# A change to a kernel

A Trainium2 kernel in Tile. Each change is traced through the code before it is run; then its result is given, and at the end why.

## The inputs

The reference program's inputs, by name, type and shape:

~~~text
x: float32 [4, 384, 32, 32]
L0_conv_x_proj_weight: float32 [4, 44, 384]
L0_conv_dt_projs_weight: float32 [4, 384, 12]
L0_conv_dt_projs_bias: float32 [4, 384]
L0_conv_A_logs: float32 [1536, 16]
L0_conv_Ds: float32 [1536]
L0_conv_ln_weight: float32 [384]
L0_conv_ln_bias: float32 [384]
L0_ffn_gate_w: float32 [384, 4]
L0_ffn_gate_b: float32 [4]
L0_ffn_w1: float32 [4, 384, 1536]
L0_ffn_b1: float32 [4, 1536]
L0_ffn_w2: float32 [4, 1536, 384]
L0_ffn_b2: float32 [4, 384]
L1_conv_w_qkv: float32 [512, 384]
L1_conv_w_out: float32 [384, 512]
L1_conv_b_out: float32 [384]
L1_ffn_c_fc_1: float32 [1536, 32]
L1_ffn_c_fc_2: float32 [1, 12]
L1_ffn_c_proj_1: float32 [32, 1536]
L1_ffn_c_proj_2: float32 [12, 1]
~~~

## The kernel

This version passes the check below.

~~~python
from contextlib import ExitStack
import numpy as np
import concourse.bass as bass
import concourse.tile as tile
from concourse import mybir
from concourse.masks import make_identity
F32 = mybir.dt.float32
AF = mybir.ActivationFunctionType
ALU = mybir.AluOpType
AX = mybir.AxisListType
PSUM = bass.MemoryType.PSUM
DRAM = bass.MemoryType.DRAM
P = 128
B = 4
D = 384
DC = D // P
HW = 32
L = HW * HW
HF = 512
NH = L // HF
KG = 4
NS = 16
R = 12
XD = R + 2 * NS
NE = 4
TOP = 2
HID = 1536
FC = HID // P
HEADS = 8
HD = 64
INNER = HEADS * HD
MB = L // P
DB = 32
NB = D // DB
NJ = P // DB
NG = NS // NJ
KR = 32
KJ = D // KR
_COLS = [
    ("alog", KG * NB * NG),
    ("dtb", KG * DC),
    ("ds", KG * DC),
    ("lnw", DC),
    ("lnb", DC),
    ("b1", NE * FC),
    ("b2", NE * DC),
    ("bout", DC),
    ("c2", DC),
]
COL = {}
_at = 0
for _name, _n in _COLS:
    COL[_name] = (_at, _at + _n)
    _at += _n
NCOL = _at
def halves(i):
    return slice(i * HF, (i + 1) * HF)
class Body:
    def __init__(self, ctx, tc, a):
        self.tc, self.nc, self.a = tc, tc.nc, a
        nc = self.nc
        const = ctx.enter_context(tc.tile_pool(name="const", bufs=1))
        self.const = const
        self.cols = const.tile([P, NCOL], F32, tag="cols", name="cols")
        nc.scalar.dma_start(out=self.cols, in_=a["cols"])
        self.ident = const.tile([P, P], F32, tag="ident", name="ident")
        make_identity(nc, self.ident)
        self.ones = const.tile([P, P], F32, tag="ones", name="ones")
        nc.gpsimd.memset(self.ones, 1.0)
        self.eps5 = const.tile([P, 1], F32, tag="eps5", name="eps5")
        nc.gpsimd.memset(self.eps5, 1e-5)
        self.eps6 = const.tile([P, 1], F32, tag="eps6", name="eps6")
        nc.gpsimd.memset(self.eps6, 1e-6)
    def col(self, name, i):
        at = COL[name][0] + i
        return self.cols[:, at : at + 1]
    def layernorm(self, src, dst, eps, psum, ptag, work):
        nc = self.nc
        for i in range(NH):
            sl = halves(i)
            mean = psum.tile([P, HF], F32, tag=ptag, name="ln_mean")
            for c in range(DC):
                nc.tensor.matmul(mean, self.ones, src[:, c, sl], start=(c == 0), stop=(c == DC - 1))
            for c in range(DC):
                nc.vector.scalar_tensor_tensor(
                    dst[:, c, sl], mean, -1.0 / D, src[:, c, sl], op0=ALU.mult, op1=ALU.add
                )
            sq = work.tile([P, DC, HF], F32, tag="ln_sq", name="ln_sq", bufs=1)
            nc.scalar.activation(sq, dst[:, :, sl], AF.Square)
            var = psum.tile([P, HF], F32, tag=ptag, name="ln_var")
            for c in range(DC):
                nc.tensor.matmul(var, self.ones, sq[:, c, :], start=(c == 0), stop=(c == DC - 1))
            std = work.tile([P, HF], F32, tag="ln_std", name="ln_std", bufs=1)
            nc.scalar.activation(std, var, AF.Sqrt, bias=eps, scale=1.0 / D)
            nc.vector.reciprocal(std, std)
            for c in range(DC):
                nc.vector.tensor_mul(dst[:, c, sl], dst[:, c, sl], std)
    def scan_layer(self, x1):
        nc, tc, a = self.nc, self.tc, self.a
        with ExitStack() as ctx:
            wp = ctx.enter_context(tc.tile_pool(name="s_w", bufs=1))
            work = ctx.enter_context(tc.tile_pool(name="s_work", bufs=2))
            dram = ctx.enter_context(tc.tile_pool(name="s_dram", bufs=2, space=DRAM))
            accp = ctx.enter_context(tc.tile_pool(name="s_acc", bufs=1, space=PSUM))
            dap = ctx.enter_context(tc.tile_pool(name="s_da", bufs=2, space=PSUM))
            psum = ctx.enter_context(tc.tile_pool(name="s_ps", bufs=2, space=PSUM))
            wx = wp.tile([P, DC, KG, XD], F32, tag="wx", name="wx")
            nc.scalar.dma_start(out=wx, in_=a["wx"].rearrange("(c p) k m -> p c k m", p=P))
            wdt = wp.tile([R, KG, D], F32, tag="wdt", name="wdt")
            nc.scalar.dma_start(out=wdt, in_=a["wdt"])
            nega = wp.tile([P, KG * NB * NG], F32, tag="nega", name="nega")
            lo, hi = COL["alog"]
            nc.scalar.activation(nega, self.cols[:, lo:hi], AF.Exp)
            nc.vector.tensor_scalar_mul(nega, nega, -1.0)
            dsum = wp.tile([P, DC], F32, tag="dsum", name="dsum")
            lo, hi = COL["ds"]
            nc.vector.tensor_reduce(
                dsum, self.cols[:, lo:hi].rearrange("p (k c) -> p c k", k=KG), AX.X, ALU.add
            )
            sel = wp.tile([P, DB], F32, tag="sel", name="sel")
            nc.vector.tensor_reduce(
                sel, self.ident.rearrange("p (n d) -> p d n", d=DB), AX.X, ALU.add
            )
            for b in range(B):
                x = work.tile([P, DC, L], F32, tag="x", name="x")
                nc.sync.dma_start(out=x, in_=a["x"][b].rearrange("(c p) l -> p c l", p=P))
                u = work.tile([P, DC, L], F32, tag="u", name="u", bufs=1)
                y = work.tile([P, DC, L], F32, tag="y", name="y", bufs=1)
                self.layernorm(x, u, self.eps6, psum, "ps", work)
                nc.scalar.preload_act_table_set("natural_log_exp_and_others")
                for k in range(KG):
                    bcs, dd = self.project(k, u, wx, wdt, work, dram, psum)
                    for c in range(DC):
                        acc = accp.tile([P, L], F32, tag="acc", name="acc")
                        for j in range(NJ):
                            self.block(k, c, j, bcs, dd, nega, sel, acc, work, dap)
                        if k == 0:
                            nc.vector.scalar_tensor_tensor(
                                y[:, c, :], u[:, c, :], dsum[:, c : c + 1], acc,
                                op0=ALU.mult, op1=ALU.add,
                            )
                        elif k % 2 == 0:
                            nc.vector.tensor_add(y[:, c, :], y[:, c, :], acc)
                        else:
                            yv = y[:, c, :].rearrange("p (h w) -> p h w", h=HW)
                            nc.vector.tensor_add(
                                yv, yv, acc.rearrange("p (w h) -> p h w", w=HW)
                            )
                self.layernorm(y, y, self.eps5, psum, "ps", work)
                for c in range(DC):
                    nc.scalar.activation(
                        y[:, c, :], y[:, c, :], AF.Gelu,
                        bias=self.col("lnb", c), scale=self.col("lnw", c),
                    )
                    nc.gpsimd.tensor_add(x[:, c, :], x[:, c, :], y[:, c, :])
                nc.sync.dma_start(out=x1[b].rearrange("(c p) l -> p c l", p=P), in_=x)
    def project(self, k, u, wx, wdt, work, dram, psum):
        nc = self.nc
        by_cols = k % 2 == 1
        def cols(ap):
            return ap.rearrange("p (h w) -> p w h", h=HW) if by_cols else ap
        def split(ap):
            return ap.rearrange("p (w h) -> p w h", h=HW) if by_cols else ap
        def part(ap, i):
            return ap[:, i * (HW // NH) : (i + 1) * (HW // NH), :] if by_cols else ap[:, halves(i)]
        xd = work.tile([XD, L], F32, tag="xd", name="xd")
        for i in range(NH):
            ps = psum.tile([P, HF], F32, tag="ps", name="xd_ps")
            for c in range(DC):
                nc.tensor.matmul(
                    split(ps[:XD, :]), wx[:, c, k, :], part(cols(u[:, c, :]), i),
                    start=(c == 0), stop=(c == DC - 1),
                )
            nc.scalar.copy(xd[:, halves(i)], ps[:XD, :])
        rows = dram.tile([2 * NS, L], F32, tag="rows", name="rows")
        nc.sync.dma_start(out=rows, in_=xd[R:XD, :])
        bcs = work.tile([P, 2, NG, L], F32, tag="bcs", name="bcs")
        view = rows.rearrange("(t g n) l -> n t g l", t=2, g=NG)
        for n in range(NJ):
            for t in range(2):
                nc.sync.dma_start(
                    out=bcs[n * DB : (n + 1) * DB, t, :, :],
                    in_=view[n, t].partition_broadcast(DB),
                )
        dd = dram.tile([2, D, L], F32, tag="dd", name="dd")
        for c in range(DC):
            d = work.tile([P, L], F32, tag="dt", name="dt")
            mag = work.tile([P, L], F32, tag="sp_e", name="sp_e", bufs=1)
            for i in range(NH):
                ps = psum.tile([P, HF], F32, tag="ps", name="dt_ps")
                nc.tensor.matmul(
                    ps, wdt[:, k, c * P : (c + 1) * P], xd[:R, halves(i)], start=True, stop=True
                )
                bias = self.col("dtb", k * DC + c)
                nc.scalar.activation(mag[:, halves(i)], ps, AF.Abs, bias=bias)
                nc.scalar.activation(d[:, halves(i)], ps, AF.Relu, bias=bias)
            one_e = work.tile([P, L], F32, tag="sp_w", name="sp_w", bufs=1)
            lnw = work.tile([P, L], F32, tag="sp_ln", name="sp_ln", bufs=1)
            nc.scalar.activation(mag, mag, AF.Exp, scale=-1.0)
            nc.scalar.activation(one_e, mag, AF.Identity, bias=1.0)
            nc.scalar.activation(lnw, one_e, AF.Ln)
            nc.vector.scalar_tensor_tensor(
                mag, one_e, 1.0, mag, op0=ALU.subtract, op1=ALU.subtract
            )
            nc.vector.tensor_sub(lnw, lnw, mag)
            nc.vector.tensor_add(d, d, lnw)
            du = work.tile([P, L], F32, tag="du", name="du")
            nc.vector.tensor_mul(split(du), split(d), cols(u[:, c, :]))
            nc.sync.dma_start(out=dd[0, c * P : (c + 1) * P, :], in_=d)
            nc.sync.dma_start(out=dd[1, c * P : (c + 1) * P, :], in_=du)
        return bcs, dd
    def block(self, k, c, j, bcs, dd, nega, sel, acc, work, dap):
        nc = self.nc
        at = c * NJ + j
        dtr = work.tile([P, 2, L], F32, tag="dtr", name="dtr", bufs=3)
        for n in range(NJ):
            nc.sync.dma_start(
                out=dtr[n * DB : (n + 1) * DB, :, :],
                in_=dd[:, at * DB : (at + 1) * DB, :].rearrange("t p l -> p t l"),
            )
        def run(ap):
            return ap[:, ::-1] if k >= 2 else ap
        for g in range(NG):
            col = (k * NB + at) * NG + g
            da = dap.tile([P, L], F32, tag="da", name="da")
            nc.scalar.activation(da, dtr[:, 0, :], AF.Exp, scale=nega[:, col : col + 1])
            bx = work.tile([P, L], F32, tag="bx", name="bx", bufs=4)
            nc.gpsimd.tensor_mul(bx, dtr[:, 1, :], bcs[:, 0, g, :])
            if col % 3 == 2:
                nc.vector.tensor_tensor_scan(run(bx), run(da), run(bx), 0.0, ALU.mult, ALU.add)
                nc.gpsimd.tensor_mul(bx, bx, bcs[:, 1, g, :])
            else:
                nc.vector.tensor_tensor_scan(run(da), run(da), run(bx), 0.0, ALU.mult, ALU.add)
                nc.vector.tensor_mul(bx, da, bcs[:, 1, g, :])
            for i in range(NH):
                nc.tensor.matmul(
                    acc[j * DB : (j + 1) * DB, halves(i)], sel, bx[:, halves(i)],
                    start=(g == 0), stop=(g == NG - 1),
                )
    def moe_layer(self, x1):
        nc, tc, a = self.nc, self.tc, self.a
        nt = B * MB
        with ExitStack() as ctx:
            wp = ctx.enter_context(tc.tile_pool(name="m_w", bufs=1))
            big = ctx.enter_context(tc.tile_pool(name="m_big", bufs=2))
            def load(e):
                w1 = big.tile([P, DC, HID], F32, tag="w1", name="w1")
                nc.sync.dma_start(out=w1, in_=a["w1"][e].rearrange("(c p) f -> p c f", p=P))
                w2 = big.tile([P, FC, D], F32, tag="w2", name="w2")
                nc.scalar.dma_start(out=w2, in_=a["w2"][e].rearrange("(f p) d -> p f d", p=P))
                return w1, w2
            loaded = load(0)
            for b in range(B):
                nc.sync.dma_start(out=self.x[b], in_=x1[b].rearrange("(c p) l -> p c l", p=P))
            wg = wp.tile([P, DC, NE], F32, tag="wg", name="wg")
            nc.sync.dma_start(out=wg, in_=a["wg"].rearrange("(c p) e -> p c e", p=P))
            bg = wp.tile([P, NE], F32, tag="bg", name="bg")
            nc.sync.dma_start(out=bg, in_=a["bg"].partition_broadcast(P))
            pick = wp.tile([NE, NE, P], F32, tag="pick", name="pick")
            nc.vector.tensor_copy(
                pick, self.ident[:NE, :NE].unsqueeze(2).to_broadcast([NE, NE, P])
            )
            xn = []
            gate_rows = wp.tile([NE, B * L], F32, tag="gate_rows", name="gate_rows")
            with (
                tc.tile_pool(name="m_ps0", bufs=2, space=PSUM) as psum,
                tc.tile_pool(name="m_ln", bufs=1) as ln_work,
            ):
                sc = wp.tile([P, nt, NE], F32, tag="sc", name="sc")
                for b in range(B):
                    xb = wp.tile([P, DC, L], F32, tag=f"xn{b}", name=f"xn{b}")
                    self.layernorm(self.x[b], xb, self.eps5, psum, "ps", ln_work)
                    xn.append(xb)
                    ps = psum.tile([P, MB, NE], F32, tag="sc_ps", name="sc_ps")
                    for m in range(MB):
                        for c in range(DC):
                            nc.tensor.matmul(
                                ps[:, m, :], xb[:, c, m * P : (m + 1) * P], wg[:, c, :],
                                start=(c == 0), stop=(c == DC - 1),
                            )
                    nc.vector.tensor_add(
                        sc[:, b * MB : (b + 1) * MB, :], ps,
                        bg.unsqueeze(1).to_broadcast([P, MB, NE]),
                    )
                self.gates(sc, wp)
                for g in range(B * L // HF):
                    ps = psum.tile([NE, HF], F32, tag="ps", name="gt_ps")
                    for m in range(HF // P):
                        nc.tensor.transpose(
                            ps[:, m * P : (m + 1) * P], sc[:, g * (HF // P) + m, :], self.ident
                        )
                    nc.vector.tensor_copy(gate_rows[:, halves(g)], ps)
            work = ctx.enter_context(tc.tile_pool(name="m_work", bufs=2))
            psum = ctx.enter_context(tc.tile_pool(name="m_ps", bufs=2, space=PSUM))
            for e in range(NE):
                w1, w2 = loaded
                if e + 1 < NE:
                    loaded = load(e + 1)
                for g in range(B * L // HF):
                    b, sl = g // NH, halves(g % NH)
                    gps = psum.tile([P, HF], F32, tag="h", name="gate_ps")
                    nc.tensor.matmul(gps, pick[:, e, :], gate_rows[:, halves(g)], start=True, stop=True)
                    gate = work.tile([P, HF], F32, tag="gate", name="gate")
                    nc.scalar.copy(gate, gps)
                    out = [psum.tile([P, HF], F32, tag=f"y{c}", name=f"y{c}") for c in range(DC)]
                    def hidden(f):
                        ps = psum.tile([P, HF], F32, tag="h", name="h_ps")
                        for c in range(DC):
                            nc.tensor.matmul(
                                ps, w1[:, c, f * P : (f + 1) * P], xn[b][:, c, sl],
                                start=(c == 0), stop=(c == DC - 1),
                            )
                        hs = work.tile([P, HF], F32, tag="hs", name="hs", bufs=4)
                        nc.scalar.activation(hs, ps, AF.Gelu, bias=self.col("b1", e * FC + f))
                        return hs
                    ahead = hidden(0)
                    for f in range(FC):
                        hs = ahead
                        if f + 1 < FC:
                            ahead = hidden(f + 1)
                        for c in range(DC):
                            nc.tensor.matmul(
                                out[c], w2[:, f, c * P : (c + 1) * P], hs,
                                start=(f == 0), stop=(f == FC - 1),
                            )
                    for c in range(DC):
                        t = work.tile([P, HF], F32, tag="t", name="t")
                        nc.vector.scalar_tensor_tensor(
                            t, out[c], self.col("b2", e * DC + c), gate, op0=ALU.add, op1=ALU.mult
                        )
                        nc.gpsimd.tensor_add(self.x[b][:, c, sl], self.x[b][:, c, sl], t)
    def gates(self, sc, pool):
        nc = self.nc
        nt = sc.shape[1]
        def over(v):
            return v.unsqueeze(2).to_broadcast([P, nt, NE])
        red = pool.tile([P, nt], F32, tag="g_red", name="g_red")
        nc.vector.tensor_reduce(red, sc, AX.X, ALU.max)
        nc.vector.tensor_sub(sc, sc, over(red))
        nc.scalar.activation(sc, sc, AF.Exp)
        nc.vector.tensor_reduce(red, sc, AX.X, ALU.add)
        nc.vector.reciprocal(red, red)
        nc.vector.tensor_mul(sc, sc, over(red))
        rank = pool.tile([P, nt, NE], F32, tag="g_rank", name="g_rank")
        cmp = pool.tile([P, nt], F32, tag="g_cmp", name="g_cmp")
        nc.vector.memset(rank, 0.0)
        for e in range(NE):
            for o in range(NE):
                if o != e:
                    op = ALU.is_ge if o < e else ALU.is_gt
                    nc.vector.tensor_tensor(cmp, sc[:, :, o], sc[:, :, e], op=op)
                    nc.vector.tensor_add(rank[:, :, e], rank[:, :, e], cmp)
        nc.vector.scalar_tensor_tensor(sc, rank, float(TOP), sc, op0=ALU.is_lt, op1=ALU.mult)
        nc.vector.tensor_reduce(red, sc, AX.X, ALU.add)
        nc.vector.tensor_scalar_add(red, red, 1e-9)
        nc.vector.reciprocal(red, red)
        nc.vector.tensor_mul(sc, sc, over(red))
    def attention_layer(self):
        nc, tc, a = self.nc, self.tc, self.a
        with ExitStack() as ctx:
            wp = ctx.enter_context(tc.tile_pool(name="a_w", bufs=1))
            work = ctx.enter_context(tc.tile_pool(name="a_work", bufs=2))
            psum = ctx.enter_context(tc.tile_pool(name="a_ps", bufs=2, space=PSUM))
            wqkv = wp.tile([P, DC, INNER], F32, tag="wqkv", name="wqkv")
            nc.sync.dma_start(out=wqkv, in_=a["wqkv"].rearrange("(c p) e -> p c e", p=P))
            wout = wp.tile([P, INNER // P, D], F32, tag="wout", name="wout")
            nc.sync.dma_start(out=wout, in_=a["wout"].rearrange("(t p) d -> p t d", p=P))
            fc1 = wp.tile([KR, HID], F32, tag="fc1", name="fc1")
            nc.scalar.dma_start(out=fc1, in_=a["fc1"])
            pj1 = wp.tile([P, FC, KR], F32, tag="pj1", name="pj1")
            nc.scalar.dma_start(out=pj1, in_=a["pj1"].rearrange("(f p) r -> p f r", p=P))
            fc2 = wp.tile([P, DC, KR], F32, tag="fc2", name="fc2")
            nc.scalar.dma_start(out=fc2, in_=a["eye1"].rearrange("(c p) r -> p c r", p=P))
            for c in range(DC):
                nc.vector.tensor_scalar_mul(fc2[:, c, :], fc2[:, c, :], self.col("c2", c))
            pj2 = wp.tile([KR, KR, KJ], F32, tag="pj2", name="pj2")
            nc.scalar.dma_start(out=pj2, in_=a["eye2"].rearrange("r (q j) -> r q j", j=KJ))
            pj2v = wp.tile([KR, KJ], F32, tag="pj2v", name="pj2v")
            nc.scalar.dma_start(out=pj2v, in_=a["pj2"].partition_broadcast(KR))
            nc.vector.tensor_mul(pj2, pj2, pj2v.unsqueeze(1).to_broadcast([KR, KR, KJ]))
            pj2 = pj2.rearrange("r q j -> r (q j)")
            vt = wp.tile([P, MB, HEADS // 2, 2, P], F32, tag="vt", name="vt")
            nc.gpsimd.memset(vt[:, :, :, 0, HD:], 1.0)
            nc.gpsimd.memset(vt[:, :, :, 1, :HD], 1.0)
            def normed(b, eps):
                xn = work.tile([P, DC, L], F32, tag="xn", name="xn")
                self.layernorm(self.x[b], xn, eps, psum, "p", work)
                return xn
            for b in range(B):
                att = self.attention(normed(b, self.eps6), wqkv, vt, work, psum)
                for c in range(DC):
                    for i in range(NH):
                        ps = psum.tile([P, HF], F32, tag="p", name="o_ps")
                        for t in range(INNER // P):
                            nc.tensor.matmul(
                                ps, wout[:, t, c * P : (c + 1) * P], att[:, t, halves(i)],
                                start=(t == 0), stop=(t == INNER // P - 1),
                            )
                        xs = self.x[b][:, c, halves(i)]
                        nc.vector.scalar_tensor_tensor(
                            xs, ps, self.col("bout", c), xs, op0=ALU.add, op1=ALU.add
                        )
                self.ffn(b, normed(b, self.eps5), fc1, fc2, pj1, pj2, work, psum)
                nc.sync.dma_start(
                    out=a["out"][b].rearrange("(c p) l -> p c l", p=P), in_=self.x[b]
                )
    def attention(self, xn, wqkv, vt, work, psum):
        nc = self.nc
        for m in range(MB):
            ps = psum.tile([P, HEADS // 2, 2, HD], F32, tag="p", name="v_ps")
            for c in range(DC):
                nc.tensor.matmul(
                    ps, xn[:, c, m * P : (m + 1) * P], wqkv[:, c, :],
                    start=(c == 0), stop=(c == DC - 1),
                )
            nc.scalar.copy(vt[:, m, :, 0, :HD], ps[:, :, 0, :])
            nc.vector.tensor_copy(vt[:, m, :, 1, HD:], ps[:, :, 1, :])
        def project(t):
            wk = [work.tile([HD + 1, L], F32, tag="wk", name="wk", bufs=3) for _ in range(2)]
            wq = [work.tile([HD + 1, L], F32, tag="wq", name="wq", bufs=3) for _ in range(2)]
            for o in range(2):
                nc.gpsimd.memset(wk[o][HD:, :], 1.0)
            for i in range(NH):
                ps = psum.tile([P, HF], F32, tag="p", name="w_ps")
                for c in range(DC):
                    nc.tensor.matmul(
                        ps, wqkv[:, c, t * P : (t + 1) * P], xn[:, c, halves(i)],
                        start=(c == 0), stop=(c == DC - 1),
                    )
                for o in range(2):
                    rows = ps[o * HD : (o + 1) * HD, :]
                    nc.vector.tensor_copy(wk[o][:HD, halves(i)], rows)
                    nc.scalar.mul(wq[o][:HD, halves(i)], rows, HD**-0.5)
            return list(zip(wk, wq))
        def maxima(wk, wq):
            neg = work.tile([P, MB], F32, tag="neg", name="neg")
            for j in range(MB):
                ps = psum.tile([P, L], F32, tag="s", name="max_ps")
                for i in range(NH):
                    nc.tensor.matmul(
                        ps[:, halves(i)], wq[:HD, j * P : (j + 1) * P], wk[:HD, halves(i)],
                        start=True, stop=True,
                    )
                nc.vector.tensor_reduce(neg[:, j : j + 1], ps, AX.X, ALU.max, negate=True)
            for i in range(NH):
                ps = psum.tile([P, HF], F32, tag="p", name="row_ps")
                for j in range(HF // P):
                    at = i * (HF // P) + j
                    nc.tensor.matmul(
                        ps[:1, j * P : (j + 1) * P], neg[:, at : at + 1], self.ident,
                        start=True, stop=True,
                    )
                nc.scalar.copy(wq[HD:, halves(i)], ps[:1, :])
        att = work.tile([P, HEADS // 2, L], F32, tag="att", name="att", bufs=1)
        def weigh(h, wk, wq):
            out = psum.tile([P, L], F32, tag="o", name="o_acc", bufs=1)
            def weights(j):
                ps = psum.tile([P, L], F32, tag="s", name="s_ps")
                for i in range(NH):
                    nc.tensor.matmul(
                        ps[:, halves(i)], wk[:, j * P : (j + 1) * P], wq[:, halves(i)],
                        start=True, stop=True,
                    )
                ex = work.tile([P, L], F32, tag="ex", name="ex", bufs=3)
                nc.scalar.activation(ex, ps, AF.Exp)
                return ex
            ahead = weights(0)
            for j in range(MB):
                ex = ahead
                if j + 1 < MB:
                    ahead = weights(j + 1)
                for i in range(NH):
                    nc.tensor.matmul(
                        out[:, halves(i)], vt[:, j, h // 2, h % 2, :], ex[:, halves(i)],
                        start=(j == 0), stop=(j == MB - 1),
                    )
            own = slice(0, HD) if h % 2 == 0 else slice(HD, P)
            sums = slice(HD, P) if h % 2 == 0 else slice(0, HD)
            inv = work.tile([P, L], F32, tag="inv", name="inv")
            nc.vector.reciprocal(inv[own, :], out[sums, :])
            nc.vector.tensor_mul(att[own, h // 2, :], out[own, :], inv[own, :])
        pending = None
        for t in range(HEADS // 2):
            for o, (wk, wq) in enumerate(project(t)):
                maxima(wk, wq)
                if pending is not None:
                    weigh(*pending)
                pending = (2 * t + o, wk, wq)
        weigh(*pending)
        return att
    def ffn(self, b, xn, fc1, fc2, pj1, pj2, work, psum):
        nc = self.nc
        z = work.tile([KR, L], F32, tag="z", name="z")
        for i in range(NH):
            ps = psum.tile([P, HF], F32, tag="p", name="z_ps")
            for c in range(DC):
                nc.tensor.matmul(
                    ps[:KR, :], fc2[:, c, :], xn[:, c, halves(i)], start=(c == 0), stop=(c == DC - 1)
                )
            nc.vector.tensor_copy(z[:, halves(i)], ps[:KR, :])
        out = psum.tile([P, L], F32, tag="o", name="f_acc", bufs=1)
        def hidden(f):
            ps = psum.tile([P, L], F32, tag="s", name="h_ps")
            for i in range(NH):
                nc.tensor.matmul(
                    ps[:, halves(i)], fc1[:, f * P : (f + 1) * P], z[:, halves(i)],
                    start=True, stop=True,
                )
            hs = work.tile([P, L], F32, tag="ex", name="hs", bufs=3)
            nc.scalar.activation(hs, ps, AF.Gelu)
            return hs
        ahead = hidden(0)
        for f in range(FC):
            hs = ahead
            if f + 1 < FC:
                ahead = hidden(f + 1)
            for i in range(NH):
                nc.tensor.matmul(
                    out[:KR, halves(i)], pj1[:, f, :], hs[:, halves(i)],
                    start=(f == 0), stop=(f == FC - 1),
                )
        y = work.tile([KR, L], F32, tag="z", name="fy")
        nc.vector.tensor_copy(y, out[:KR, :])
        for c in range(DC):
            for i in range(NH):
                ps = psum.tile([P, HF], F32, tag="p", name="fo_ps")
                nc.tensor.matmul(
                    ps, pj2[:, c * P : (c + 1) * P], y[:, halves(i)], start=True, stop=True
                )
                xs = self.x[b][:, c, halves(i)]
                nc.vector.tensor_add(xs, xs, ps)
def build(nc, a):
    with tile.TileContext(nc) as tc, ExitStack() as ctx:
        body = Body(ctx, tc, a)
        dram = ctx.enter_context(tc.tile_pool(name="x1", bufs=1, space=DRAM))
        x1 = [dram.tile([D, L], F32, tag=f"x1_{b}", name=f"x1_{b}") for b in range(B)]
        body.scan_layer(x1)
        xp = ctx.enter_context(tc.tile_pool(name="xp", bufs=1))
        body.x = [xp.tile([P, DC, L], F32, tag=f"x{b}", name=f"x{b}") for b in range(B)]
        body.moe_layer(x1)
        body.attention_layer()
def layouts(inputs):
    i = {k: np.asarray(v) for k, v in inputs.items()}
    def vec(v, lead):
        return np.moveaxis(v.reshape(*lead, P, -1), len(lead), 0).reshape(P, -1)
    packed = {
        "alog": np.ascontiguousarray(
            i["L0_conv_A_logs"].reshape(KG, NB, DB, NG, NJ).transpose(4, 2, 0, 1, 3)
        ).reshape(P, -1),
        "dtb": vec(i["L0_conv_dt_projs_bias"], (KG, DC)),
        "ds": vec(i["L0_conv_Ds"], (KG, DC)),
        "lnw": vec(i["L0_conv_ln_weight"], (DC,)),
        "lnb": vec(i["L0_conv_ln_bias"], (DC,)),
        "b1": vec(i["L0_ffn_b1"], (NE, FC)),
        "b2": vec(i["L0_ffn_b2"], (NE, DC)),
        "bout": vec(i["L1_conv_b_out"], (DC,)),
        "c2": vec(np.tile(i["L1_ffn_c_fc_2"].reshape(-1), KR), (DC,)),
    }
    eye = np.repeat(np.eye(KR, dtype=np.float32), KJ, axis=0)
    arrays = {
        "x": i["x"].reshape(B, D, L),
        "cols": np.concatenate([packed[n] for n, _ in _COLS], axis=1),
        "wx": i["L0_conv_x_proj_weight"].transpose(2, 0, 1),
        "wdt": i["L0_conv_dt_projs_weight"].transpose(2, 0, 1),
        "wg": i["L0_ffn_gate_w"],
        "bg": i["L0_ffn_gate_b"],
        "w1": i["L0_ffn_w1"],
        "w2": i["L0_ffn_w2"],
        "wqkv": i["L1_conv_w_qkv"].T,
        "wout": i["L1_conv_w_out"].T,
        "fc1": i["L1_ffn_c_fc_1"].T,
        "pj1": i["L1_ffn_c_proj_1"].T,
        "pj2": i["L1_ffn_c_proj_2"].reshape(-1),
        "eye1": eye,
        "eye2": eye.T,
    }
    return {k: np.ascontiguousarray(v) for k, v in arrays.items()}
def kernel(**inputs):
    import concourse.bacc as bacc
    from concourse.bass_utils import run_bass_kernel_spmd
    arrays = layouts(inputs)
    nc = bacc.Bacc("TRN2", target_bir_lowering=False, num_devices=1)
    a = {
        k: nc.dram_tensor(f"in_{k}", v.shape, mybir.dt.from_np(v.dtype), kind="ExternalInput").ap()
        for k, v in arrays.items()
    }
    a["out"] = nc.dram_tensor("out_0", (B, D, L), F32, kind="ExternalOutput").ap()
    build(nc, a)
    r = run_bass_kernel_spmd(nc, [{f"in_{k}": v for k, v in arrays.items()}], core_ids=[0])
    return r.results[0]["out_0"].reshape(B, D, HW, HW)
~~~

## The check

Each version is built for the chip and then run in the instruction-level simulator with its race detector on. The run must end, and the outputs must be finite and agree with the reference within bounds. A version can fail by a data race, a semaphore race, a deadlock, NaN or inf, wrong values, a read of memory that it has not written, or a refusal by the build. The simulator fills memory that was never written with NaN and refuses most reads of bytes that still belong to an earlier tile. Tile gives a tile its slot at its first write; tiles of one tag take their slots in the order in which the code first writes them, while other ready work may be reordered; a deadlock over slots is found when the kernel is built.

## Change 1, to the kernel above

~~~diff
--- before.py
+++ after.py
@@ -28,6 +28,7 @@
 FC = HID // P
 HEADS = 8
 HD = 64
+LIMIT = 1e30
 INNER = HEADS * HD
 MB = L // P
 DB = 32
@@ -357,6 +358,7 @@
         nc.vector.tensor_mul(sc, sc, over(red))
     def attention_layer(self):
         nc, tc, a = self.nc, self.tc, self.a
+        flag = self.const.tile([1, 1], mybir.dt.int32, tag="flag", name="flag")
         with ExitStack() as ctx:
             wp = ctx.enter_context(tc.tile_pool(name="a_w", bufs=1))
             work = ctx.enter_context(tc.tile_pool(name="a_work", bufs=2))
@@ -365,46 +367,231 @@
             nc.sync.dma_start(out=wqkv, in_=a["wqkv"].rearrange("(c p) e -> p c e", p=P))
             wout = wp.tile([P, INNER // P, D], F32, tag="wout", name="wout")
             nc.sync.dma_start(out=wout, in_=a["wout"].rearrange("(t p) d -> p t d", p=P))
-            fc1 = wp.tile([KR, HID], F32, tag="fc1", name="fc1")
-            nc.scalar.dma_start(out=fc1, in_=a["fc1"])
-            pj1 = wp.tile([P, FC, KR], F32, tag="pj1", name="pj1")
-            nc.scalar.dma_start(out=pj1, in_=a["pj1"].rearrange("(f p) r -> p f r", p=P))
-            fc2 = wp.tile([P, DC, KR], F32, tag="fc2", name="fc2")
-            nc.scalar.dma_start(out=fc2, in_=a["eye1"].rearrange("(c p) r -> p c r", p=P))
-            for c in range(DC):
-                nc.vector.tensor_scalar_mul(fc2[:, c, :], fc2[:, c, :], self.col("c2", c))
-            pj2 = wp.tile([KR, KR, KJ], F32, tag="pj2", name="pj2")
-            nc.scalar.dma_start(out=pj2, in_=a["eye2"].rearrange("r (q j) -> r q j", j=KJ))
-            pj2v = wp.tile([KR, KJ], F32, tag="pj2v", name="pj2v")
-            nc.scalar.dma_start(out=pj2v, in_=a["pj2"].partition_broadcast(KR))
-            nc.vector.tensor_mul(pj2, pj2, pj2v.unsqueeze(1).to_broadcast([KR, KR, KJ]))
-            pj2 = pj2.rearrange("r q j -> r (q j)")
-            vt = wp.tile([P, MB, HEADS // 2, 2, P], F32, tag="vt", name="vt")
-            nc.gpsimd.memset(vt[:, :, :, 0, HD:], 1.0)
-            nc.gpsimd.memset(vt[:, :, :, 1, :HD], 1.0)
+            fc1, fc2, pj1, pj2 = self.ffn_weights(wp)
+            spread = wp.tile([2 * MB, MB, 2, HD], F32, tag="spread", name="spread")
+            nc.vector.tensor_copy(
+                spread.rearrange("k m o d -> k (m o) d"),
+                self.ident[: 2 * MB, : 2 * MB].unsqueeze(2).to_broadcast([2 * MB, 2 * MB, HD]),
+            )
+            sums = wp.tile([P, B, HEADS // 2, MB * 2, NH], F32, tag="sums", name="sums")
             def normed(b, eps):
                 xn = work.tile([P, DC, L], F32, tag="xn", name="xn")
                 self.layernorm(self.x[b], xn, eps, psum, "p", work)
                 return xn
             for b in range(B):
-                att = self.attention(normed(b, self.eps6), wqkv, vt, work, psum)
-                for c in range(DC):
-                    for i in range(NH):
-                        ps = psum.tile([P, HF], F32, tag="p", name="o_ps")
-                        for t in range(INNER // P):
-                            nc.tensor.matmul(
-                                ps, wout[:, t, c * P : (c + 1) * P], att[:, t, halves(i)],
-                                start=(t == 0), stop=(t == INNER // P - 1),
-                            )
-                        xs = self.x[b][:, c, halves(i)]
-                        nc.vector.scalar_tensor_tensor(
-                            xs, ps, self.col("bout", c), xs, op0=ALU.add, op1=ALU.add
-                        )
+                nc.sync.dma_start(
+                    out=self.x2[b].rearrange("(c p) l -> p c l", p=P), in_=self.x[b]
+                )
+                att = self.attention(normed(b, self.eps6), wqkv, spread, sums[:, b], work, psum)
+                self.project_out(b, att, wout, psum)
                 self.ffn(b, normed(b, self.eps5), fc1, fc2, pj1, pj2, work, psum)
                 nc.sync.dma_start(
                     out=a["out"][b].rearrange("(c p) l -> p c l", p=P), in_=self.x[b]
                 )
-    def attention(self, xn, wqkv, vt, work, psum):
+            top = wp.tile([P, 1], F32, tag="top", name="top")
+            nc.vector.tensor_reduce(top, sums.rearrange("p b t m i -> p (b t m i)"), AX.X, ALU.max)
+            ps = psum.tile([P, HF], F32, tag="p", name="top_ps")
+            nc.tensor.matmul(ps[:1, :P], top, self.ident, start=True, stop=True)
+            nc.vector.tensor_reduce(top[:1, :], ps[:1, :P], AX.X, ALU.max)
+            nc.vector.tensor_scalar(flag, top[:1, :], LIMIT, None, op0=ALU.is_gt)
+        return flag
+    def ffn_weights(self, wp):
+        nc, a = self.nc, self.a
+        fc1 = wp.tile([P, HID], F32, tag="fc1", name="fc1")
+        pj2 = wp.tile([P, KR, KJ], F32, tag="pj2", name="pj2")
+        pj2v = wp.tile([P, KJ], F32, tag="pj2v", name="pj2v")
+        for r in range(P // KR):
+            rows = slice(r * KR, (r + 1) * KR)
+            nc.scalar.dma_start(out=fc1[rows, :], in_=a["fc1"])
+            nc.scalar.dma_start(
+                out=pj2[rows], in_=a["eye2"].rearrange("r (q j) -> r q j", j=KJ)
+            )
+        nc.scalar.dma_start(out=pj2v, in_=a["pj2"].partition_broadcast(P))
+        nc.vector.tensor_mul(pj2, pj2, pj2v.unsqueeze(1).to_broadcast([P, KR, KJ]))
+        pj2 = pj2.rearrange("r q j -> r (q j)")
+        pj1 = wp.tile([P, FC, KR], F32, tag="pj1", name="pj1")
+        nc.scalar.dma_start(out=pj1, in_=a["pj1"].rearrange("(f p) r -> p f r", p=P))
+        eye1 = wp.tile([P, DC, KR], F32, tag="eye1", name="eye1")
+        nc.scalar.dma_start(out=eye1, in_=a["eye1"].rearrange("(c p) r -> p c r", p=P))
+        fc2 = wp.tile([P, DC, P // KR, KR], F32, tag="fc2", name="fc2")
+        for c in range(DC):
+            for r in range(P // KR):
+                nc.vector.tensor_scalar_mul(fc2[:, c, r, :], eye1[:, c, :], self.col("c2", c))
+        return fc1, fc2, pj1, pj2
+    def project_out(self, b, att, wout, psum):
+        nc = self.nc
+        for c in range(DC):
+            for i in range(NH):
+                ps = psum.tile([P, HF], F32, tag="p", name="o_ps")
+                for t in range(INNER // P):
+                    nc.tensor.matmul(
+                        ps, wout[:, t, c * P : (c + 1) * P], att[:, t, halves(i)],
+                        start=(t == 0), stop=(t == INNER // P - 1),
+                    )
+                xs = self.x[b][:, c, halves(i)]
+                nc.vector.scalar_tensor_tensor(
+                    xs, ps, self.col("bout", c), xs, op0=ALU.add, op1=ALU.add
+                )
+    def attention(self, xn, wqkv, spread, sums, work, psum):
+        nc = self.nc
+        vt = work.tile([P, MB, INNER], F32, tag="vt", name="vt", bufs=1)
+        for m in range(MB):
+            ps = psum.tile([P, HF], F32, tag="p", name="v_ps")
+            for c in range(DC):
+                nc.tensor.matmul(
+                    ps, xn[:, c, m * P : (m + 1) * P], wqkv[:, c, :],
+                    start=(c == 0), stop=(c == DC - 1),
+                )
+            nc.vector.tensor_copy(vt[:, m, :], ps)
+        def project(t):
+            w = work.tile([P, L], F32, tag="w", name="w")
+            for i in range(NH):
+                ps = psum.tile([P, HF], F32, tag="p", name="w_ps")
+                for c in range(DC):
+                    nc.tensor.matmul(
+                        ps, wqkv[:, c, t * P : (t + 1) * P], xn[:, c, halves(i)],
+                        start=(c == 0), stop=(c == DC - 1),
+                    )
+                nc.vector.tensor_copy(w[:, halves(i)], ps)
+            return w
+        att = work.tile([P, HEADS // 2, L], F32, tag="att", name="att", bufs=1)
+        def scores(t, w, j):
+            ex = work.tile([P, 2, L], F32, tag="ex", name="ex", bufs=3)
+            for i in range(NH):
+                ps = psum.tile([P, 2, HF], F32, tag="s", name="s_ps")
+                for o in range(2):
+                    rows = slice(o * HD, (o + 1) * HD)
+                    nc.tensor.matmul(
+                        ps[:, o, :], w[rows, j * P : (j + 1) * P], w[rows, halves(i)],
+                        start=True, stop=True,
+                    )
+                for o in range(2):
+                    nc.scalar.activation(
+                        ex[:, o, halves(i)], ps[:, o, :], AF.Exp, scale=HD**-0.5,
+                        accum_out=sums[:, t, 2 * j + o, i : i + 1],
+                    )
+            return ex
+        def outputs(t, j, ex, out):
+            for i in range(NH):
+                for o in range(2):
+                    cols = slice(o * HD, (o + 1) * HD)
+                    nc.tensor.matmul(
+                        out[cols, halves(i)], vt[:, j, (2 * t + o) * HD : (2 * t + o + 1) * HD],
+                        ex[:, o, halves(i)], start=(j == 0), stop=(j == MB - 1),
+                    )
+        def divide(t):
+            inv = work.tile([P, 2 * MB], F32, tag="inv", name="inv")
+            nc.vector.tensor_add(inv, sums[:, t, :, 0], sums[:, t, :, 1])
+            nc.vector.reciprocal(inv, inv)
+            ps = psum.tile([P, HF], F32, tag="p", name="inv_ps")
+            nc.tensor.matmul(ps[: 2 * MB, :P], inv, self.ident, start=True, stop=True)
+            rows = work.tile([2 * MB, P], F32, tag="inv_rows", name="inv_rows")
+            nc.vector.tensor_copy(rows, ps[: 2 * MB, :P])
+            for i in range(NH):
+                ps = psum.tile([P, HF], F32, tag="p", name="bc_ps")
+                for j in range(HF // P):
+                    m = i * (HF // P) + j
+                    nc.tensor.matmul(
+                        ps[:, j * P : (j + 1) * P], spread[:, m, :, :].rearrange("k o d -> k (o d)"),
+                        rows, start=True, stop=True,
+                    )
+                nc.vector.tensor_mul(att[:, t, halves(i)], att[:, t, halves(i)], ps)
+        w = project(0)
+        ahead = scores(0, w, 0)
+        for t in range(HEADS // 2):
+            out = psum.tile([P, L], F32, tag="o", name="o_acc", bufs=1)
+            for j in range(MB):
+                ex = ahead
+                if j == 0 and t + 1 < HEADS // 2:
+                    following = project(t + 1)
+                if j + 1 < MB:
+                    ahead = scores(t, w, j + 1)
+                elif t + 1 < HEADS // 2:
+                    w = following
+                    ahead = scores(t + 1, w, 0)
+                outputs(t, j, ex, out)
+            nc.vector.tensor_copy(att[:, t, :], out)
+            divide(t)
+        return att
+    def ffn(self, b, xn, fc1, fc2, pj1, pj2, work, psum):
+        nc = self.nc
+        z = work.tile([P, L], F32, tag="z", name="z")
+        for i in range(NH):
+            ps = psum.tile([P, HF], F32, tag="p", name="z_ps")
+            for c in range(DC):
+                nc.tensor.matmul(
+                    ps, fc2[:, c].rearrange("p r k -> p (r k)"), xn[:, c, halves(i)],
+                    start=(c == 0), stop=(c == DC - 1),
+                )
+            nc.vector.tensor_copy(z[:, halves(i)], ps)
+        out = psum.tile([P, L], F32, tag="o", name="f_acc", bufs=1)
+        nq = P // KR
+        def hidden(q, i):
+            both = []
+            for h in range(nq // 2):
+                ps = psum.tile([P, 2, HF], F32, tag="s", name="h_ps")
+                for o in range(2):
+                    r = 2 * h + o
+                    rows = slice(r * KR, (r + 1) * KR)
+                    f = q * nq + r
+                    nc.tensor.matmul(
+                        ps[:, o, :], fc1[rows, f * P : (f + 1) * P], z[rows, halves(i)],
+                        start=True, stop=True,
+                    )
+                hs = work.tile([P, 2, HF], F32, tag="hs", name="hs", bufs=4)
+                nc.scalar.activation(hs, ps, AF.Gelu)
+                both.append(hs)
+            return both
+        steps = [(q, i) for i in range(NH) for q in range(FC // nq)]
+        ahead = hidden(*steps[0])
+        for n, (q, i) in enumerate(steps):
+            both = ahead
+            if n + 1 < len(steps):
+                ahead = hidden(*steps[n + 1])
+            for r in range(nq):
+                nc.tensor.matmul(
+                    out[r * KR : (r + 1) * KR, halves(i)], pj1[:, q * nq + r, :],
+                    both[r // 2][:, r % 2, :], start=(q == 0), stop=(q == FC // nq - 1),
+                )
+        y = work.tile([P, L], F32, tag="z", name="fy")
+        nc.vector.tensor_copy(y, out)
+        for c in range(DC):
+            for i in range(NH):
+                ps = psum.tile([P, HF], F32, tag="p", name="fo_ps")
+                nc.tensor.matmul(
+                    ps, pj2[:, c * P : (c + 1) * P], y[:, halves(i)], start=True, stop=True
+                )
+                xs = self.x[b][:, c, halves(i)]
+                nc.vector.tensor_add(xs, xs, ps)
+    def attention_layer_exact(self):
+        nc, tc, a = self.nc, self.tc, self.a
+        with ExitStack() as ctx:
+            wp = ctx.enter_context(tc.tile_pool(name="e_w", bufs=1))
+            work = ctx.enter_context(tc.tile_pool(name="e_work", bufs=2))
+            psum = ctx.enter_context(tc.tile_pool(name="e_ps", bufs=2, space=PSUM))
+            wqkv = wp.tile([P, DC, INNER], F32, tag="wqkv", name="wqkv")
+            nc.sync.dma_start(out=wqkv, in_=a["wqkv"].rearrange("(c p) e -> p c e", p=P))
+            wout = wp.tile([P, INNER // P, D], F32, tag="wout", name="wout")
+            nc.sync.dma_start(out=wout, in_=a["wout"].rearrange("(t p) d -> p t d", p=P))
+            fc1, fc2, pj1, pj2 = self.ffn_weights(wp)
+            vt = wp.tile([P, MB, HEADS // 2, 2, P], F32, tag="vt", name="vt")
+            nc.gpsimd.memset(vt[:, :, :, 0, HD:], 1.0)
+            nc.gpsimd.memset(vt[:, :, :, 1, :HD], 1.0)
+            def normed(b, eps):
+                xn = work.tile([P, DC, L], F32, tag="xn", name="xn", bufs=1)
+                self.layernorm(self.x[b], xn, eps, psum, "p", work)
+                return xn
+            for b in range(B):
+                nc.sync.dma_start(
+                    out=self.x[b], in_=self.x2[b].rearrange("(c p) l -> p c l", p=P)
+                )
+                att = self.attention_exact(normed(b, self.eps6), wqkv, vt, work, psum)
+                self.project_out(b, att, wout, psum)
+                self.ffn(b, normed(b, self.eps5), fc1, fc2, pj1, pj2, work, psum)
+                nc.sync.dma_start(
+                    out=a["out"][b].rearrange("(c p) l -> p c l", p=P), in_=self.x[b]
+                )
+    def attention_exact(self, xn, wqkv, vt, work, psum):
         nc = self.nc
         for m in range(MB):
             ps = psum.tile([P, HEADS // 2, 2, HD], F32, tag="p", name="v_ps")
@@ -476,7 +663,7 @@
                     )
             own = slice(0, HD) if h % 2 == 0 else slice(HD, P)
             sums = slice(HD, P) if h % 2 == 0 else slice(0, HD)
-            inv = work.tile([P, L], F32, tag="inv", name="inv")
+            inv = work.tile([P, L], F32, tag="inv", name="inv", bufs=1)
             nc.vector.reciprocal(inv[own, :], out[sums, :])
             nc.vector.tensor_mul(att[own, h // 2, :], out[own, :], inv[own, :])
         pending = None
@@ -488,47 +675,6 @@
                 pending = (2 * t + o, wk, wq)
         weigh(*pending)
         return att
-    def ffn(self, b, xn, fc1, fc2, pj1, pj2, work, psum):
-        nc = self.nc
-        z = work.tile([KR, L], F32, tag="z", name="z")
-        for i in range(NH):
-            ps = psum.tile([P, HF], F32, tag="p", name="z_ps")
-            for c in range(DC):
-                nc.tensor.matmul(
-                    ps[:KR, :], fc2[:, c, :], xn[:, c, halves(i)], start=(c == 0), stop=(c == DC - 1)
-                )
-            nc.vector.tensor_copy(z[:, halves(i)], ps[:KR, :])
-        out = psum.tile([P, L], F32, tag="o", name="f_acc", bufs=1)
-        def hidden(f):
-            ps = psum.tile([P, L], F32, tag="s", name="h_ps")
-            for i in range(NH):
-                nc.tensor.matmul(
-                    ps[:, halves(i)], fc1[:, f * P : (f + 1) * P], z[:, halves(i)],
-                    start=True, stop=True,
-                )
-            hs = work.tile([P, L], F32, tag="ex", name="hs", bufs=3)
-            nc.scalar.activation(hs, ps, AF.Gelu)
-            return hs
-        ahead = hidden(0)
-        for f in range(FC):
-            hs = ahead
-            if f + 1 < FC:
-                ahead = hidden(f + 1)
-            for i in range(NH):
-                nc.tensor.matmul(
-                    out[:KR, halves(i)], pj1[:, f, :], hs[:, halves(i)],
-                    start=(f == 0), stop=(f == FC - 1),
-                )
-        y = work.tile([KR, L], F32, tag="z", name="fy")
-        nc.vector.tensor_copy(y, out[:KR, :])
-        for c in range(DC):
-            for i in range(NH):
-                ps = psum.tile([P, HF], F32, tag="p", name="fo_ps")
-                nc.tensor.matmul(
-                    ps, pj2[:, c * P : (c + 1) * P], y[:, halves(i)], start=True, stop=True
-                )
-                xs = self.x[b][:, c, halves(i)]
-                nc.vector.tensor_add(xs, xs, ps)
 def build(nc, a):
     with tile.TileContext(nc) as tc, ExitStack() as ctx:
         body = Body(ctx, tc, a)
@@ -538,7 +684,11 @@
         xp = ctx.enter_context(tc.tile_pool(name="xp", bufs=1))
         body.x = [xp.tile([P, DC, L], F32, tag=f"x{b}", name=f"x{b}") for b in range(B)]
         body.moe_layer(x1)
-        body.attention_layer()
+        body.x2 = [dram.tile([D, L], F32, tag=f"x2_{b}", name=f"x2_{b}") for b in range(B)]
+        flag = body.attention_layer()
+        over = nc.values_load(flag[0:1, 0:1], min_val=0, max_val=1)
+        with tc.If(over > 0):
+            body.attention_layer_exact()
 def layouts(inputs):
     i = {k: np.asarray(v) for k, v in inputs.items()}
     def vec(v, lead):
~~~

### Trace

1. Diff inventory.
   - `LIMIT` is new. `flag` is an int32 `[1, 1]` tile in `const`.
   - `attention_layer` gets `ffn_weights`, `spread`, `sums`, a DMA of `x` to `x2`, and a closing reduction to `flag`.
   - `ffn_weights` replicates `fc1`, `fc2` and `pj2` over four 32-row blocks. `project_out` is the old loop moved.
   - `attention` has no maximum, uses one projection `w`, takes sums by `accum_out`, and divides late. `ffn` uses row and column tiles.
   - The old path becomes `attention_layer_exact`, with `xn` and `inv` at `bufs=1`.
   - `build` adds `x2`, `values_load` and `tc.If`.

2. PSUM space.
   - In `a_ps`, tag `p` is 2 x 1 bank, `s` `[P, 2, HF]` is 2 x 2 banks and `o` is 1 x 2 banks: 8 of 8.
   - `e_ps` has the same tags and widths (`max_ps`, `s_ps` and the `h_ps` of `ffn` are 4 KiB), so 8 again. The two pools are never open together.

3. SBUF space, padding rows to 32 B.
   - `const`: 1152+512+512+32+32, now +32 for `flag` = 2272.
   - `a_w`: 6144x3+1536+64+1536+384+1536+4096+2048+32 = 29664.
   - `a_work`: xn 24576, ln 8192, vt 16384, w 8192, att 16384, ex 24576, inv 128, inv_rows 1024, z 8192, hs 16384 = 124032.
   - With `xp` 49152 the fast layer totals 205120, against 224-16 KiB = 212992.

4. The exact layer is tighter.
   - `e_w`: 6144x2+11200+32768 = 56256.
   - `e_work`: 12288+8192+12288+12288+64+16384+12288+4096+8192+16384 = 102464.
   - Adding `xp` and `const` gives 210144, which leaves 2848 bytes.
   - The scan phase: `s_work` 200704, `s_w` 9184, `const` 2272 = 212160. Only the 32 bytes of `flag` are new there, and 832 remain.
   - The MoE phase goes from 210464 to 210496. No phase crosses 212992.

5. Does omitting separate sums over keys give the wrong denominator? `ex` rows are keys `j*P+p` and its columns are queries. `accum_out=sums[:, t, 2 * j + o, i : i + 1]` therefore sums over queries. Both matmul operands are slices of the same `w`, so the score matrix is symmetric. The row sum of key n equals the column sum of query n. The old code also filled `wk` and `wq` from one `ps`.

6. The division for t=0.
   - `inv` is `[128, 16]`, and `inv.T @ ident` is `[16, 128]`.
   - `spread[k, m, o, d]` is `ident[k, 2m+o]`, so the matmul of `spread[:, m]` (16 x 128) with `rows` puts `rows[2m+o, p]` at partition `o*64+d`, column p.
   - `att` holds head `2t+o` at the same partitions. For i=1, j=3, m=7 uses k=14 and 15, the last rows. Values agree.

7. Are `sums` read before being written? Each b, t runs j=0..7, o and i, so all 32 columns of that t are written before `divide(t)`. The four batches cover the whole tile before `top` reads it. An ACTIVATE gives an accumulator output, and these columns are its destination, each named once.

8. Row tiles. In `scores`, o=0 uses rows 0-63 and o=1 uses rows 64-127. Their outputs `ps[:, 0, :]` and `ps[:, 1, :]` are 2 KiB apart, so they lie in different banks. In `hidden`, r=0..3 takes row groups 0, 32, 64, 96 into four banks over two `s` tiles. The Trainium skill's PSUM page forbids different row tiles in one bank at once; these four do not share any. A slot is reused only after its ACT reader.

9. Column tiles and zero regions. `outputs` writes partitions 0-63 and 64-127 of one bank, each with `start=(j == 0)`. By the PSUM page `first_mm` clears only the quadrants written, so o=1 does not erase o=0. In `ffn`, `out[r * KR : (r + 1) * KR]` is exactly one quadrant per r, opened at q=0 and closed at q=2. These groups are independent.

10. FFN algebra. `z` holds four copies of 32 rows. `f = q * nq + r` covers 0..11. Each quadrant of `y` is a partial sum over three f values, and `pj2`, replicated over 128 rows, adds the quadrants. `pj2v` is broadcast to all 128 partitions, and the loop over r writes every row of `fc1` and `pj2`.

11. Slots and deadlock.
    - `ex` has 3 slots with two live. `w` has 2: `project(t + 1)` is written at j=0, when `w` of t-1 was last read by its j=7 scores.
    - `o` has one slot: `tensor_copy(att[:, t, :], out)` precedes the first `outputs(t + 1, ...)`, while the scores issued ahead use only `s`.
    - `hs` has 4 slots: two current and two ahead. Step n+1 reuses those of n-1, whose `pj1` matmuls were already issued.
    - `z` and `fy` take the two `z` slots. No cycle is left.

12. `x2[b]` is copied before `project_out` changes `x[b]`. Both are tiles, so the write-after-read is tracked. The fallback reads `x2` after that copy.

13. The flag. `top.T @ ident` gives `[1, 128]`, reduced to `top[:1]` after the matmul has read `top`. `is_gt` yields 0 or 1 into int32 on VectorE, SBUF to SBUF. `values_load` reads a tile, so its producer is visible. Inside `tc.If` all instructions form one unit. How the builder lowers the load and the branch is not printed.

14. Could `Exp` without the maximum overflow? The diagonal is |q|²/8 on layer-normed inputs, and overflow needs about 88. If it did, inf times 0 in the `top` matmul gives NaN, and `is_gt` would likely not raise the flag. The weights' scale is not printed. For weights near 1/sqrt(384), the diagonal is about 8 and sums stay far below 1e30, so the branch is skipped.

15. Weighing: no certain fault is found. Remaining risks are input magnitude (inf), the branch's build, and SBUF margins of 832 and 2848 bytes. The riskiest new access is the pair of row-tile score matmuls sharing one `s` tile; the `ps[:, o, :]` output closes it by giving each its own bank. A pass is expected.

Verdict before the run: it passes the check (chance of passing: 80 in 100).

### Result

The version passed the check. It also gave the right result on a Trainium2 chip.

## Why change 1 passed

A near version was refused by the build:

~~~text
ValueError: Not enough space for pool "e_work" with 104.0625 kb per partition, max_allocated=0 in MemoryType.SB. There was 102.6875 kb per partition left
  Pool allocated at kernel.py:570
  line 738, in kernel: build(nc, a)
  line 679, in build: with tile.TileContext(nc) as tc, ExitStack() as ctx:
~~~

From that version to this one:

~~~diff
--- before.py
+++ after.py
@@ -93,6 +93,6 @@
                 nc.tensor.matmul(var, self.ones, sq[:, c, :], start=(c == 0), stop=(c == DC - 1))
             std = work.tile([P, HF], F32, tag="ln_std", name="ln_std", bufs=1)
-            nc.scalar.activation(std, var, AF.Ln, bias=eps, scale=1.0 / D)
-            nc.scalar.activation(std, std, AF.Exp, scale=-0.5)
+            nc.scalar.activation(std, var, AF.Sqrt, bias=eps, scale=1.0 / D)
+            nc.vector.reciprocal(std, std)
             for c in range(DC):
                 nc.vector.tensor_mul(dst[:, c, sl], dst[:, c, sl], std)
@@ -664,5 +664,5 @@
             own = slice(0, HD) if h % 2 == 0 else slice(HD, P)
             sums = slice(HD, P) if h % 2 == 0 else slice(0, HD)
-            inv = work.tile([P, L], F32, tag="inv", name="inv")
+            inv = work.tile([P, L], F32, tag="inv", name="inv", bufs=1)
             nc.vector.reciprocal(inv[own, :], out[sums, :])
             nc.vector.tensor_mul(att[own, h // 2, :], out[own, :], inv[own, :])
~~~

The tightest new place is SBUF in `attention_layer_exact`. The shared `ffn` now gives `hs` its own tag, four slots of 4096 bytes, 16384 in all. In the earlier kernel `hs` shared tag `ex`, which left room for two slots each of `xn` and `inv`. The change pays those bytes back: `xn` with `bufs=1` frees 12288, and `inv = work.tile([P, L], F32, tag="inv", name="inv", bufs=1)` frees 4096.

The near version kept two slots for `inv`. Its `e_work` is then 106560 bytes, exactly the 104.0625 kb in the message, against 102.6875 kb (105152 bytes) left. It was 1408 bytes over. One slot less makes 102464 bytes, 100.0625 kb, which fits with 2688 to spare if the same space is left.

The deciding rule is the message's: a pool must fit in the bytes left per partition. One slot of `inv` costs no correctness, since each `weigh` writes it and reads it in its next line, and Tile orders the reuse.

The outputs held on these inputs; whether `flag` was raised is not printed. The diagonal score is non-negative, so no sum vanishes, and `flag` sends finite sums above `LIMIT` to the exact layer. An infinite sum meets the NaN question of step 14, and no such run is shown.

The trace in hindsight. Step 4 decided it: its `e_work` of 102464, with `inv` at one slot, agrees byte for byte with the message less 4096.

Its "which leaves 2848 bytes" is false by the message. 105152 left less 102464 gives 2688. The printed tiles predict 105312 left, so 160 bytes are held by something not printed. The scan figure "832 remain" omits any such bytes too; its true value was not reported.

Step 15 repeats both margins. The other totals recount correctly. Step 1 is wrong on `fc2`: its four copies are 32-column blocks along the free dimension, not row blocks; only `fc1` and `pj2` are repeated over rows. Step 14 rests on a guess about weight scale and about NaN in `is_gt`. Step 13 leaves the lowering of the branch open. The pass settles that the branch builds and that these inputs give finite, correct values; no run on an overflowing input is shown.

To carry over. When a shared helper gives a tile its own tag, or a second layer reuses it beside larger weights, add up every pool open at that moment in bytes and check which `bufs` pays for the growth. Leave slack for bytes that the printed tiles do not show.
